# A change to a kernel

A Trainium2 kernel in raw Bass. Each change is traced through the code before it is run; then its result is given, and at the end why.

## The inputs

The reference program's inputs, by name, type and shape:

~~~text
L0_attn_a_x: float32 [1, 2048, 128]
L0_attn_a_Wq: float32 [128, 128]
L0_attn_a_Wk: float32 [128, 128]
L0_attn_a_Wv: float32 [128, 128]
L0_attn_a_Wo: float32 [128, 128]
L0_attn_b_qkv_w: float32 [128, 384]
L0_attn_b_qkv_b: float32 [384]
L0_attn_b_out_w: float32 [128, 128]
L0_attn_b_out_b: float32 [128]
L0_ffn_ln1_g: float32 [128]
L0_ffn_ln1_b: float32 [128]
L0_ffn_Wqkv: float32 [128, 384]
L0_ffn_bqkv: float32 [384]
L0_ffn_Wo: float32 [128, 128]
L0_ffn_bo: float32 [128]
L0_ffn_ln2_g: float32 [128]
L0_ffn_ln2_b: float32 [128]
L0_ffn_gate_w: float32 [128, 8]
L0_ffn_W1: float32 [8, 128, 512]
L0_ffn_b1: float32 [8, 512]
L0_ffn_W2: float32 [8, 512, 128]
L0_ffn_b2: float32 [8, 128]
L0_ffn_rW1: float32 [128, 512]
L0_ffn_rb1: float32 [512]
L0_ffn_rW2: float32 [512, 128]
L0_ffn_rb2: float32 [128]
L0_ffn_coef_w: float32 [128, 2]
L0_ffn_coef_b: float32 [2]
~~~

## The kernel

This version passes the check below. Parts that the changes do not touch are left out, as marked.

~~~python
from contextlib import ExitStack
import concourse.bass as bass
from concourse import mybir
from concourse.alu_op_type import AluOpType as ALU
F32, BF16 = mybir.dt.float32, mybir.dt.bfloat16
ACT = mybir.ActivationFunctionType
AX = mybir.AxisListType
P = 128
T, D, H, DH = 2048, 128, 16, 8
TILES = T // P
CHUNK = 512
CT = CHUNK // P
CHUNKS = T // CHUNK
QUAD = 4
QUADS = H // QUAD
PAIRS = H // 2
SLOT = 64
MCOL = 48
FFN, EXPERTS = 512, 8
NE = EXPERTS + 1
FC = FFN // P
SCALE = DH ** -0.5
MASKED = -1e30
UNIT = 1024
LEAD = 21
NQ = 4
Q_PARTS = (0, 0, 1, 1, 0, 2)
K_PARTS = (0, 1, 0, 1, 2, 0)
# ... lines 29 to 44 left out
    first = [next(i for i, u in enumerate(units) if u[0] == b) for b in range(NQ)]
# ... lines 46 to 66 left out
        sched.append(e)
    return keys, start, steps, len(units), sched[:LEAD + early], sched[LEAD + early:]
def build(nc, x, a_wq, a_wk, a_wv, a_wo, l_wqkv, l_bqkv, l_wo, l_bo, ln1_g, ln1_b, f_wqkv, f_bqkv,
          f_wo, f_bo, ln2_g, ln2_b, gate_w, w1, b1, w2, b2, rw1, rb1, rw2, rb2, coef_w, coef_b, out):
    top = ExitStack()
    def sb(name, cols, dt=F32, parts=P):
        return top.enter_context(nc.sbuf_tensor(name, [parts, cols], dt))
    def sem(name):
        return top.enter_context(nc.semaphore(name))
    made = {}
    def phase_sems(phase, names):
        if phase in made:
            with nc.Block() as block:
                @block.sync
                def _(sp):
                    for h in made[phase].values():
                        sp.sem_clear(h)
        else:
            made[phase] = {n: sem(f"{phase}_{n}") for n in names}
        return made[phase]
    X = sb("X", T)
    U = sb("U", T)
    XH = sb("XH", T)
    QT = sb("QT", TILES * H * SLOT, BF16)
    KT = sb("KT", PAIRS * T, BF16)
    V = sb("V", T)
    AR = sb("AR", 19456)
    W2S = sb("W2S", NE * FC * D)
    IDF = sb("IDF", P)
    IDB = sb("IDB", P, BF16)
    MQK = sb("MQK", P, BF16)
    MKQ = sb("MKQ", P, BF16)
    UPTO = sb("UPTO", P)
    ONES = sb("ONES", P)
    MHALF = sb("MHALF", TILES)
    AW = sb("AW", 4 * D)
    LW = sb("LW", 4 * D)
    FW = sb("FW", 4 * D)
    LB = sb("LB", 4 * D)
    FB = sb("FB", 4 * D)
    GB = sb("GB", 4)
    GC = sb("GC", EXPERTS + 2)
    GCB = sb("GCB", EXPERTS + 2)
    RANK = sb("RANK", EXPERTS)
    B1T = sb("B1T", NE * FC)
    B2S = sb("B2S", D, F32, NE)
    ST6 = sb("ST6", CT * 6)
    MV = sb("MV", CT * 2)
    VE = sb("VE", CT)
    RSTD = sb("RSTD", CT)
    MX = sb("MX", NQ * CT * QUAD * 2)
    NM = sb("NM", 2 * CT * QUAD)
    RC = sb("RC", CT * QUAD)
    PS = top.enter_context(nc.psum_tensor("PS", [P, 8 * 512], F32))
    def bank(i, n=1):
        return PS[:, 512 * i:512 * (i + n)]
    def arena(at, cols, dt=F32):
        words = cols if dt == F32 else cols // 2
        v = AR[:, at:at + words]
        return v if dt == F32 else v.bitcast(dt)
    s_in, s_cst, s_wt, s_wtc = sem("inputs_loaded"), sem("constants_made"), sem("a_weights_turned"), sem("a_weights_kept")
    RAW = arena(0, 4 * D)
    B1R = arena(512, P)
    with nc.Block() as block:
        @block.sync
        def _(sp):
            n = 0
# ... lines 134 to 147 left out
            for dst, src in loads:
                sp.dma_start(dst, src).then_inc(s_in, 16)
                n += 16
            sp.wait_ge(s_in, n)
        n_loads = 1 + 4 + 4 + 4 + 4 + 3 + 2 + 2 + NE
        @block.gpsimd
        def _(pool):
            pool.memset(IDF[:, :], 0.0).then_inc(s_cst, 1)
            pool.memset(ONES[:, :], 1.0).then_inc(s_cst, 1)
            pool.memset(MQK[:, :], 0.0).then_inc(s_cst, 1)
            pool.memset(MKQ[:, :], 0.0).then_inc(s_cst, 1)
            pool.memset(MHALF[:, :], -0.5).then_inc(s_cst, 1)
            pool.memset(GCB[:, 0:EXPERTS], 0.0).then_inc(s_cst, 1)
            for e in range(EXPERTS):
                pool.memset(RANK[:, e:e + 1], float(EXPERTS - e)).then_inc(s_cst, 1)
            pool.wait_ge(s_cst, 6 + EXPERTS)
            pool.affine_select(out=IDF[:, :], in_=IDF[:, :], compare_op=ALU.not_equal, fill=1.0, base=0,
                               pattern=[[-1, P]], channel_multiplier=1).then_inc(s_cst, 1)
            pool.affine_select(out=MQK[:, :], in_=MQK[:, :], compare_op=ALU.is_ge, fill=MASKED, base=0,
                               pattern=[[-1, P]], channel_multiplier=1).then_inc(s_cst, 1)
            pool.affine_select(out=MKQ[:, :], in_=MKQ[:, :], compare_op=ALU.is_ge, fill=MASKED, base=0,
                               pattern=[[1, P]], channel_multiplier=-1).then_inc(s_cst, 1)
            pool.affine_select(out=UPTO[:, :], in_=ONES[:, :], compare_op=ALU.is_ge, fill=0.0, base=0,
                               pattern=[[1, P]], channel_multiplier=-1).then_inc(s_cst, 1)
            pool.wait_ge(s_cst, 10 + EXPERTS)
            pool.tensor_copy(IDB[:, :], IDF[:, :]).then_inc(s_cst, 1)
        @block.tensor
        def _(pe):
            pe.wait_ge(s_cst, 10 + EXPERTS)
            pe.wait_ge(s_in, 16 * n_loads)
            for i in range(4):
                pe.transpose(bank(0)[:, D * i:D * i + D], RAW[:, D * i:D * i + D], IDF[:, :])
            n = NE * FC
            pe.transpose(bank(1)[:, 0:n], B1R[0:n, :], IDF[0:n, 0:n]).then_inc(s_wt, 1)
        @block.scalar
        def _(act):
            act.wait_ge(s_wt, 1)
            act.copy(AW[:, :], bank(0)).then_inc(s_wtc, 1)
            act.copy(B1T[:, :], bank(1)[:, 0:NE * FC]).then_inc(s_wtc, 1)
        @block.vector
        def _(dve):
            dve.memset(QT[:, :].bitcast(F32), 0.0).then_inc(s_wtc, 1)
    def norm_dve(dve, s, c, j, n, src, dst):
        k = n * c + j
        if k:
            dve.wait_ge(s["xh"], CT * k)
        for i in range(CT):
            dve.bn_stats(ST6[:, 6 * i:6 * i + 6], src[:, bass.ds((CT * c + i) * P, P)]).then_inc(s["st"], 1)
        dve.wait_ge(s["st"], CT * k + CT)
        for i in range(CT):
            dve.bn_aggr(MV[:, 2 * i:2 * i + 2], ST6[:, 6 * i:6 * i + 6]).then_inc(s["mv"], 1)
        dve.wait_ge(s["mv"], CT * k + CT)
        dve.wait_ge(s["rstd"], k + 1)
        for i in range(CT):
            dve.tensor_scalar(dst[:, bass.ds((CT * c + i) * P, P)], src[:, bass.ds((CT * c + i) * P, P)],
                              MV[:, 2 * i:2 * i + 1], RSTD[:, i:i + 1], ALU.subtract, ALU.mult).then_inc(s["xh"], 1)
    def norm_pool(pool, s, k):
        pool.wait_ge(s["mv"], CT * k + CT)
        if k:
            pool.wait_ge(s["xh"], CT * k)
        pool.tensor_scalar(VE[:, :], MV[:, :].rearrange("p (t two) -> p t two", two=2)[:, :, 1], 1e-5, None,
                           ALU.add).then_inc(s["ve"], 1)
        pool.wait_ge(s["ve"], k + 1)
        pool.tensor_tensor(RSTD[:, :], VE[:, :], MHALF[:, 0:CT], ALU.pow).then_inc(s["rstd"], 1)
    def prepare(kind):
        s = phase_sems("prepare", ("st", "mv", "ve", "rstd", "xh", "turned", "xt", "qkv", "qk", "v",
                                            "a0", "r1", "a1", "a2", "tok", "ktp", "kte", "e", "ones", "bias"))
        W = {"a": AW, "f": FW, "l": LW}[kind]
        B = {"a": None, "f": FB, "l": LB}[kind]
        norms = 2 if kind == "f" else 1
        KTOK = [arena(4096 * p // 2 * 1, 4096, BF16) for p in range(2)]
        QK = [arena(4096 + 1024 * p, 1024) for p in range(2)]
        R1 = [arena(6144 + 1024 * p, 1024) for p in range(2)]
        A = [[arena(8192 + 512 * (3 * p + i), 1024, BF16) for i in range(3)] for p in range(2)]
        XT = [arena(11264 + 512 * p, 512) for p in range(2)]
        TB = [bank(0), bank(1)]
        G = [bank(2, 3), bank(5, 3)]
        QF = KT[:, :].bitcast(F32)
# ... lines 226 to 393 left out
    def attention(causal):
# ... lines 395 to 398 left out
        PR = [arena(2048 * i, 2048) for i in range(2)]
        QM = [arena(4096 + 512 * b, 1024, BF16) for b in range(NQ)]
        QA = [arena(6144 + 1024 * b, QUAD * CHUNK, BF16) for b in range(NQ)]
        QB = [arena(10240 + 1024 * i, QUAD * CHUNK, BF16) for i in range(2)]
        CTX = arena(12288, 512)
        CN = arena(12800, 512)
        KC = arena(13312, 2 * T, BF16)
        KN = arena(15360, 2 * T, BF16)
        VC = arena(17408, TILES * QUAD * 32)
        parts = [-(-(CT * (b + 1) * P if causal else T) // UNIT) for b in range(NQ)]
        MB = [bank(0, 2), bank(2, 2)]
        SB = [bank(4), bank(5)]
        ACC, MISC = bank(6), bank(7)
# ... lines 412 to 414 left out
        before = {k: sum(j[0] == k for e in lead_in for j in e["jobs"]) for k in ("qa", "qb", "ctx")}
        EV = {"qa": "qae", "qb": "qbe", "ctx": "ctxe"}
# ... lines 417 to 497 left out
        seen_lead, _ = seen_before(lead_in, zero, zero)
        per = {"qa": NQ, "qb": NQ, "ctx": NQ}
        seen_body, seen_end = seen_before(body, before, per)
        def in_quad(e, last):
            keep = lambda x: not (last and x[0])
            return [u for u in e["units"] if keep(u)], [j for j in e["jobs"] if not (last and j[1])]
        def pe_products(pe, g, list_):
            for u, i in list_:
                pe_unit(pe, g, *u, in_next=u[0] == 1, only=i)
# ... lines 507 to 620 left out
        for st, e in enumerate(body):
# ... lines 622 to 650 left out
            pool.tensor_tensor(dst, cn, rc, ALU.mult).then_inc(s["done"], 1)
        with nc.Block() as block:
            @block.sync
            def _(sp):
                sp.dma_start(kv(KN), kv(KT[:, :])[:, 2:4, :]).then_inc(s["kn"], 16)
                with sp.Fori(0, QUADS - 2) as g:
                    sp.wait_ge(s["kc"], g + 2)
                    sp.wait_ge(s["score"], per_quad * (g + 1) + lead_units)
                    sp.dma_start(kv(KN), kv(KT[:, :])[:, bass.ds(2 * g + 4, 2), :]).then_inc(s["kn"], 16)
            @block.gpsimd
            def _(pool):
                pool.sem_inc(s["done"], 1)
                for b in range(NQ):
                    pool_stage(pool, 0, b)
                with pool.Fori(0, QUADS - 1) as g:
                    for b in range(NQ):
                        pool_stage(pool, g + 1, b)
                        pool_context(pool, g, b)
                for b in range(NQ):
                    pool_context(pool, QUADS - 1, b)
# ... lines 671 to 690 left out
            def _(act):
                for name in ("exp", "acc", "ctxe"):
                    act.sem_inc(s[name], 1)
                for e in lead_in:
                    for job in e["jobs"]:
                        act_job(act, 0, *job)
                with act.Fori(0, QUADS - 1) as g:
                    act_body(act, g, False)
                act_body(act, QUADS - 1, True)
            @block.tensor
            def _(pe):
                for name in ("pv", "ctx"):
                    pe.sem_inc(s[name], 1)
                pe.wait_ge(s["kc"], 1)
                pe.wait_ge(s["qset"], NQ + 2)
                for st, e in enumerate(lead_in):
                    for k, job in enumerate(e["jobs"]):
                        pe_job(pe, 0, *job, seen_lead[st][k])
                    for u in e["units"]:
                        pe_unit(pe, 0, *u, in_next=False)
                pe.wait_ge(s["vset"], 2)
                with pe.Fori(0, QUADS - 1) as g:
                    pe_body(pe, g, False)
                pe_body(pe, QUADS - 1, True)
    def project_out(W, dst_of, res):
        s = phase_sems("project", ("t", "te", "o", "oe"))
        CTT = [arena(512 * p, 512) for p in range(2)]
        with nc.Block() as block:
            @block.tensor
            def _(pe):
                def turn(c):
                    if c >= 2:
                        pe.wait_ge(s["te"], c - 1)
                    for i in range(CT):
                        ins = pe.transpose(bank(c % 2)[:, P * i:P * i + P], XH[:, (CT * c + i) * P:(CT * c + i + 1) * P], IDF[:, :])
                    ins.then_inc(s["t"], 1)
                turn(0)
                for c in range(CHUNKS):
                    if c + 1 < CHUNKS:
                        turn(c + 1)
                    pe.wait_ge(s["te"], c + 1)
                    if c >= 2:
                        pe.wait_ge(s["oe"], c - 1)
                    for i in range(CT):
                        ins = pe.matmul(bank(2 + c % 2)[:, P * i:P * i + P], CTT[c % 2][:, P * i:P * i + P], W, start=True, stop=True)
                    ins.then_inc(s["o"], 1)
            @block.scalar
            def _(act):
                for c in range(CHUNKS):
                    act.wait_ge(s["t"], c + 1)
                    if c >= 2:
                        act.wait_ge(s["o"], c - 1)
                    act.copy(CTT[c % 2], bank(c % 2)).then_inc(s["te"], 1)
            @block.vector
            def _(dve):
                for c in range(CHUNKS):
                    dve.wait_ge(s["o"], c + 1)
                    a = slice(CHUNK * c, CHUNK * c + CHUNK)
                    dve.tensor_tensor(dst_of[:, a], bank(2 + c % 2), res[:, a], ALU.add).then_inc(s["oe"], 1)
    def experts():
        s = phase_sems("experts", ("w", "st", "mv", "ve", "rstd", "xh", "t", "xt", "lg", "r", "ex", "sw",
                                            "stt", "sts", "b2", "h", "gelu", "y", "acc", "xx"))
        W1S = QT[:, :].bitcast(F32)
        W1R = arena(0, FFN)
        XTT = KT[:, :].bitcast(F32)[:, 0:T]
        HT = [KT[:, :].bitcast(F32)[:, T + 2048 * i:T + 2048 * (i + 1)] for i in range(2)]
        L = arena(512, TILES * 10)
        EX = arena(768, TILES * 10)
        G1 = arena(1024, TILES * 8)
        R = arena(1280, 16 * TILES)
        SW = arena(2048, TILES * NE)
        SWT = arena(2304, T)
        def w1(e, f):
            if e == EXPERTS:
                return W1R[:, P * f:P * f + P]
            return W1S[:, FFN * e + P * f:FFN * e + P * f + P]
        def v3(a, n):
            return a.rearrange("p (t n) -> p t n", n=n)
        def col(a):
            return a.unsqueeze(2)
        with nc.Block() as block:
            @block.sync
            def _(sp):
                sp.dma_start(W1S.rearrange("p (e f) -> p e f", f=FFN)[:, 0:EXPERTS, :], w1_in.rearrange("e p f -> p e f")).then_inc(s["w"], 16)
                sp.dma_start(W1R, rw1).then_inc(s["w"], 16)
            @block.gpsimd
            def _(pool):
                for c in range(CHUNKS):
                    norm_pool(pool, s, c)
                pool.tensor_tensor(X[:, :], X[:, :], U[:, :], ALU.add).then_inc(s["xx"], 1)
            @block.vector
            def _(dve):
                for c in range(CHUNKS):
                    norm_dve(dve, s, c, 0, 1, U, XH)
                n = [0]
                def then(ins):
                    n[0] += 1
                    ins.then_inc(s["r"], 1)
                    dve.wait_ge(s["r"], n[0])
                r = lambda i: R[:, 16 * i:16 * i + 16]
                dve.wait_ge(s["lg"], TILES)
                then(dve.tensor_tensor(v3(L, 10), v3(bank(4)[:, 0:160], 10), GCB[:, :].unsqueeze(1).to_broadcast([P, TILES, 10]), ALU.add))
                dve.tensor_reduce(r(0), v3(L, 10)[:, :, 0:8], AX.X, ALU.max)
# ... lines 794 to 797 left out
                then(dve.tensor_tensor(v3(G1, 8), v3(G1, 8), RANK[:, :].unsqueeze(1).to_broadcast([P, TILES, 8]), ALU.mult))
                then(dve.tensor_reduce(r(2), v3(G1, 8), AX.X, ALU.max))
                then(dve.tensor_tensor(v3(G1, 8), v3(G1, 8), col(r(2)).to_broadcast([P, TILES, 8]), ALU.is_equal))
                dve.wait_ge(s["ex"], 1)
                dve.tensor_reduce(r(3), v3(EX, 10)[:, :, 0:8], AX.X, ALU.add)
                then(dve.tensor_reduce(r(4), v3(EX, 10)[:, :, 8:10], AX.X, ALU.add))
                dve.reciprocal(r(5), r(3))
                then(dve.reciprocal(r(6), r(4)))
                then(dve.tensor_tensor(r(7), r(5), r(6), ALU.mult))
                then(dve.tensor_tensor(r(8), r(7), v3(EX, 10)[:, :, 8], ALU.mult))
                dve.tensor_tensor(v3(SW, NE)[:, :, 0:8], v3(G1, 8), col(r(8)).to_broadcast([P, TILES, 8]), ALU.mult)
                dve.tensor_tensor(v3(SW, NE)[:, :, 8], r(6), v3(EX, 10)[:, :, 9], ALU.mult).then_inc(s["sw"], 1)
                dve.wait_ge(s["sw"], 1)
                dve.wait_ge(s["xx"], 1)
                for c in range(CHUNKS):
                    dve.wait_ge(s["b2"], c + 1)
                    a = slice(CHUNK * c, CHUNK * c + CHUNK)
                    dve.tensor_tensor(X[:, a], X[:, a], bank(6 + c % 2), ALU.add).then_inc(s["acc"], 1)
                with dve.Fori(0, CHUNKS) as c:
                    for e in range(NE):
                        k = NE * c + e
                        dve.wait_ge(s["y"], 1 + k + 1)
                        dve.wait_ge(s["acc"], CHUNKS + k)
                        for i in range(CT):
                            a = bass.ds((CT * c + i) * P, P)
                            ins = dve.scalar_tensor_tensor(out=X[:, a], in0=bank(6 + e % 2)[:, P * i:P * i + P],
                                                           scalar=SW[:, bass.ds((CT * c + i) * NE + e, 1)], in1=X[:, a],
                                                           op0=ALU.mult, op1=ALU.add)
                        ins.then_inc(s["acc"], 1)
            @block.scalar
            def _(act):
                act.sem_inc(s["gelu"], 1)
                for c in range(CHUNKS):
                    act.wait_ge(s["t"], c + 1)
                    act.activation(XTT[:, CHUNK * c:CHUNK * c + CHUNK], bank(c % 2), ACT.Identity, bias=GB[:, 3:4],
                                   scale=GB[:, 2:3]).then_inc(s["xt"], 1)
                act.wait_ge(s["r"], 3)
                act.activation(EX, EX, ACT.Exp).then_inc(s["ex"], 1)
                for c in range(CHUNKS):
                    act.wait_ge(s["stt"], c + 1)
                    act.copy(SWT[0:NE, CHUNK * c:CHUNK * c + CHUNK], bank(2 + c % 2)[0:NE, :]).then_inc(s["sts"], 1)
                with act.Fori(0, CHUNKS) as c:
                    for e in range(NE):
                        k = NE * c + e
                        act.wait_ge(s["y"], 1 + NE * c + max(e - 1, 0))
                        for f in range(FC):
                            act.wait_ge(s["h"], FC * k + f + 1)
                            act.activation(HT[e % 2][:, CHUNK * f:CHUNK * f + CHUNK], bank(2 + f), ACT.Gelu,
                                           bias=B1T[:, FC * e + f:FC * e + f + 1]).then_inc(s["gelu"], 1)
            @block.tensor
            def _(pe):
                pe.sem_inc(s["y"], 1)
                for c in range(CHUNKS):
                    pe.wait_ge(s["xh"], CT * (c + 1))
                    if c >= 2:
                        pe.wait_ge(s["xt"], c - 1)
                    for i in range(CT):
                        ins = pe.transpose(bank(c % 2)[:, P * i:P * i + P], XH[:, (CT * c + i) * P:(CT * c + i + 1) * P], IDF[:, :])
                    ins.then_inc(s["t"], 1)
                for t in range(TILES):
                    if t % CT == 0:
                        pe.wait_ge(s["xt"], t // CT + 1)
                    pe.matmul(bank(4)[:, 10 * t:10 * t + 10], XTT[:, P * t:P * t + P], GC[:, :], start=True, stop=True).then_inc(s["lg"], 1)
                pe.wait_ge(s["sw"], 1)
                for c in range(CHUNKS):
                    if c >= 2:
                        pe.wait_ge(s["sts"], c - 1)
                    for i in range(CT):
                        t = CT * c + i
                        ins = pe.transpose(bank(2 + c % 2)[0:NE, P * i:P * i + P], SW[:, NE * t:NE * t + NE], IDF[:, :])
                    ins.then_inc(s["stt"], 1)
                for c in range(CHUNKS):
                    pe.wait_ge(s["sts"], c + 1)
                    if c >= 2:
                        pe.wait_ge(s["acc"], c - 1)
                    for i in range(CT):
                        t = CT * c + i
                        ins = pe.matmul(bank(6 + c % 2)[:, P * i:P * i + P], SWT[0:NE, P * t:P * t + P], B2S[:, :], start=True, stop=True)
                    ins.then_inc(s["b2"], 1)
                pe.wait_ge(s["w"], 32)
                pe.wait_ge(s["acc"], CHUNKS)
                def second(c, e):
                    k = NE * c + e
                    pe.wait_ge(s["gelu"], 1 + FC * k + FC)
                    pe.wait_ge(s["acc"], CHUNKS + NE * c + max(e - 1, 0))
                    for i in range(CT):
                        for f in range(FC):
                            ins = pe.matmul(bank(6 + e % 2)[:, P * i:P * i + P], HT[e % 2][:, CHUNK * f + P * i:CHUNK * f + P * i + P],
                                            W2S[:, (FC * e + f) * D:(FC * e + f + 1) * D], start=f == 0, stop=f == FC - 1)
                    ins.then_inc(s["y"], 1)
                with pe.Fori(0, CHUNKS) as c:
                    for e in range(NE):
                        k = NE * c + e
                        for f in range(FC):
                            if e == 0:
                                pe.wait_ge(s["gelu"], 1 + FC * k)
                            else:
                                pe.wait_ge(s["gelu"], 1 + FC * (k - 1) + f + 1)
                            pe.matmul(bank(2 + f), w1(e, f), XTT[:, bass.ds(CHUNK * c, CHUNK)], start=True, stop=True).then_inc(s["h"], 1)
                        if e:
                            second(c, e - 1)
                    second(c, NE - 1)
    w1_in = w1
    def linear_attention():
        s = phase_sems("linear", ("kv", "ks", "c", "prod", "red", "eps", "rcp", "o"))
        N = H * E1 * DH
        QF = KT[:, :].bitcast(F32).rearrange("p (c q i d) -> p c q i d", q=2, i=CT, d=D)
        V1 = QT[:, :].bitcast(F32)[:, 0:TILES * H * E1]
        KV = [arena(1280 * i, N) for i in range(2)]
        KS = [arena(2560 + 1280 * i, N) for i in range(2)]
        PROD = arena(5120, N)
        RED = arena(6400, H * E1)
        DEN = arena(6656, H)
        RDEN = arena(6688, H)
        C = [PS[:, 2048 * i:2048 * i + N] for i in range(2)]
        def hed(a):
            return a.rearrange("p (h e d) -> p h e d", e=E1, d=DH)
        with nc.Block() as block:
            @block.gpsimd
            def _(pool):
                pool.memset(KS[0], 0.0).then_inc(s["ks"], 1)
                for t in range(TILES):
                    i = t % 2
                    k = QF[:, t // CT, 1, t % CT, :].rearrange("p (h d) -> p h d", d=DH).unsqueeze(2).to_broadcast([P, H, E1, DH])
                    v = V1[:, H * E1 * t:H * E1 * (t + 1)].rearrange("p (h e) -> p h e", e=E1).unsqueeze(3).to_broadcast([P, H, E1, DH])
                    if t >= 2:
                        pool.wait_ge(s["c"], t - 1)
                    pool.tensor_tensor(hed(KV[i]), k, v, ALU.mult).then_inc(s["kv"], 1)
                    if t + 1 < TILES:
                        pool.wait_ge(s["kv"], t + 1)
                        if t >= 1:
                            pool.wait_ge(s["c"], t)
                        pool.wait_ge(s["ks"], t + 1)
                        pool.tensor_tensor(KS[1 - i], KS[i], KV[i], ALU.add).then_inc(s["ks"], 1)
            @block.tensor
            def _(pe):
                for t in range(TILES):
                    i = t % 2
                    pe.wait_ge(s["kv"], t + 1)
                    pe.wait_ge(s["ks"], t + 1)
                    if t >= 2:
                        pe.wait_ge(s["prod"], t - 1)
                    for a in range(0, N, 512):
                        b = min(a + 512, N)
                        pe.matmul(C[i][:, a:b], UPTO[:, :], KV[i][:, a:b], start=True, stop=False)
                        ins = pe.matmul(C[i][:, a:b], ONES[:, :], KS[i][:, a:b], start=False, stop=True)
                    ins.then_inc(s["c"], 1)
            @block.vector
            def _(dve):
                for t in range(TILES):
                    i = t % 2
                    q = QF[:, t // CT, 0, t % CT, :].rearrange("p (h d) -> p h d", d=DH).unsqueeze(2).to_broadcast([P, H, E1, DH])
                    dve.wait_ge(s["c"], t + 1)
                    dve.tensor_tensor(hed(PROD), hed(C[i]), q, ALU.mult).then_inc(s["prod"], 1)
                    dve.wait_ge(s["prod"], t + 1)
                    dve.tensor_reduce(RED, PROD.rearrange("p (n d) -> p n d", d=DH), AX.X, ALU.add).then_inc(s["red"], 1)
                    dve.wait_ge(s["red"], t + 1)
                    red = RED.rearrange("p (h e) -> p h e", e=E1)
                    dve.tensor_scalar(DEN, red[:, :, DH], 1e-6, None, ALU.add).then_inc(s["eps"], 1)
                    dve.wait_ge(s["eps"], t + 1)
                    dve.reciprocal(RDEN, DEN).then_inc(s["rcp"], 1)
                    dve.wait_ge(s["rcp"], t + 1)
                    dve.tensor_tensor(XH[:, P * t:P * t + P].rearrange("p (h d) -> p h d", d=DH), red[:, :, 0:DH],
                                      RDEN.unsqueeze(2).to_broadcast([P, H, DH]), ALU.mult).then_inc(s["o"], 1)
    def ffn():
        prepare("f")
        attention(False)
        project_out(FW[:, 3 * D:4 * D], U, U)
        experts()
    def restore_padding(tag):
        done = sem(tag)
        with nc.Block() as block:
            @block.vector
            def _(dve):
                dve.memset(QT[:, :].bitcast(F32), 0.0).then_inc(done, 1)
    prepare("a")
    attention(True)
    project_out(AW[:, 3 * D:4 * D], X, X)
    ffn()
    prepare("l")
    linear_attention()
    project_out(LW[:, 3 * D:4 * D], X, X)
    restore_padding("zero_q")
    ffn()
    s_out = sem("output_stored")
    with nc.Block() as block:
        @block.sync
        def _(sp):
            sp.dma_start(out.rearrange("b (t p) d -> p (b t) d", p=P), X[:, :].rearrange("p (t d) -> p t d", d=D)).then_inc(s_out, 16)
            sp.wait_ge(s_out, 16)
    top.close()
_INS = ["L0_attn_a_x", "L0_attn_a_Wq", "L0_attn_a_Wk", "L0_attn_a_Wv", "L0_attn_a_Wo", "L0_attn_b_qkv_w",
# ... lines 990 to 993 left out
def kernel(**inputs):
# ... lines 995 to 999 left out
    arrays, args = {}, []
    for name in _INS:
        a = _np.ascontiguousarray(inputs[name])
        arrays[f"in_{name}_dram"] = a
        args.append(nc.dram_tensor(f"in_{name}_dram", a.shape, _mybir.dt.from_np(a.dtype), kind="ExternalInput").ap())
    args.append(nc.dram_tensor("out_dram", (1, T, D), F32, kind="ExternalOutput").ap())
    build(nc, *args)
    r = _run(nc, [arrays], core_ids=[0])
    return r.results[0]["out_dram"]
~~~

## The check

Each version is built for the chip and then run in the instruction-level simulator with its race detector on. The run must end, and the outputs must be finite and agree with the reference within bounds. A version can fail by a data race, a semaphore race, a deadlock, NaN or inf, wrong values, a read of memory that it has not written, or a refusal by the build. The simulator fills memory that was never written with NaN and refuses most reads of bytes that still belong to an earlier tile.

## Change 1, to the kernel above

~~~diff
--- before.py
+++ after.py
@@ -3,6 +3,7 @@
 from concourse import mybir
 from concourse.alu_op_type import AluOpType as ALU
 F32, BF16 = mybir.dt.float32, mybir.dt.bfloat16
+I32, U32 = mybir.dt.int32, mybir.dt.uint32
 ACT = mybir.ActivationFunctionType
 AX = mybir.AxisListType
 P = 128
@@ -19,6 +20,7 @@
 FFN, EXPERTS = 512, 8
 NE = EXPERTS + 1
 FC = FFN // P
+SLOT_TILES = (TILES + EXPERTS - 1 + 1) // 2 * 2
 SCALE = DH ** -0.5
 MASKED = -1e30
 UNIT = 1024
@@ -67,7 +69,7 @@
         sched.append(e)
     return keys, start, steps, len(units), sched[:LEAD + early], sched[LEAD + early:]
 def build(nc, x, a_wq, a_wk, a_wv, a_wo, l_wqkv, l_bqkv, l_wo, l_bo, ln1_g, ln1_b, f_wqkv, f_bqkv,
-          f_wo, f_bo, ln2_g, ln2_b, gate_w, w1, b1, w2, b2, rw1, rb1, rw2, rb2, coef_w, coef_b, out):
+          f_wo, f_bo, ln2_g, ln2_b, gate_w, w1, b1, w2, b2, rw1, rb1, rw2, rb2, coef_w, coef_b, out, xs, ys):
     top = ExitStack()
     def sb(name, cols, dt=F32, parts=P):
         return top.enter_context(nc.sbuf_tensor(name, [parts, cols], dt))
@@ -110,6 +112,8 @@
     RANK = sb("RANK", EXPERTS)
     B1T = sb("B1T", NE * FC)
     B2S = sb("B2S", D, F32, NE)
+    NUM = sb("NUM", SLOT_TILES)
+    FULL = sb("FULL", TILES)
     ST6 = sb("ST6", CT * 6)
     MV = sb("MV", CT * 2)
     VE = sb("VE", CT)
@@ -127,6 +131,8 @@
     s_in, s_cst, s_wt, s_wtc = sem("inputs_loaded"), sem("constants_made"), sem("a_weights_turned"), sem("a_weights_kept")
     RAW = arena(0, 4 * D)
     B1R = arena(512, P)
+    ZERO = arena(1024, SLOT_TILES * D)
+    s_zero, s_slots = sem("zeros_made"), sem("slots_zeroed")
     with nc.Block() as block:
         @block.sync
         def _(sp):
@@ -148,7 +154,11 @@
             for dst, src in loads:
                 sp.dma_start(dst, src).then_inc(s_in, 16)
                 n += 16
+            sp.wait_ge(s_zero, 1)
+            sp.dma_start(xs.rearrange("(t p) d -> p t d", p=P), ZERO.rearrange("p (t d) -> p t d", d=D)).then_inc(s_slots, 16)
+            sp.wait_ge(s_slots, 16)
             sp.wait_ge(s_in, n)
+        n_set = 6 + EXPERTS + SLOT_TILES + TILES
         n_loads = 1 + 4 + 4 + 4 + 4 + 3 + 2 + 2 + NE
         @block.gpsimd
         def _(pool):
@@ -160,7 +170,11 @@
             pool.memset(GCB[:, 0:EXPERTS], 0.0).then_inc(s_cst, 1)
             for e in range(EXPERTS):
                 pool.memset(RANK[:, e:e + 1], float(EXPERTS - e)).then_inc(s_cst, 1)
-            pool.wait_ge(s_cst, 6 + EXPERTS)
+            for j in range(SLOT_TILES):
+                pool.memset(NUM[:, j:j + 1], float(j)).then_inc(s_cst, 1)
+            for j in range(TILES):
+                pool.memset(FULL[:, j:j + 1], float(P * j)).then_inc(s_cst, 1)
+            pool.wait_ge(s_cst, n_set)
             pool.affine_select(out=IDF[:, :], in_=IDF[:, :], compare_op=ALU.not_equal, fill=1.0, base=0,
                                pattern=[[-1, P]], channel_multiplier=1).then_inc(s_cst, 1)
             pool.affine_select(out=MQK[:, :], in_=MQK[:, :], compare_op=ALU.is_ge, fill=MASKED, base=0,
@@ -169,11 +183,11 @@
                                pattern=[[1, P]], channel_multiplier=-1).then_inc(s_cst, 1)
             pool.affine_select(out=UPTO[:, :], in_=ONES[:, :], compare_op=ALU.is_ge, fill=0.0, base=0,
                                pattern=[[1, P]], channel_multiplier=-1).then_inc(s_cst, 1)
-            pool.wait_ge(s_cst, 10 + EXPERTS)
+            pool.wait_ge(s_cst, n_set + 4)
             pool.tensor_copy(IDB[:, :], IDF[:, :]).then_inc(s_cst, 1)
         @block.tensor
         def _(pe):
-            pe.wait_ge(s_cst, 10 + EXPERTS)
+            pe.wait_ge(s_cst, n_set + 4)
             pe.wait_ge(s_in, 16 * n_loads)
             for i in range(4):
                 pe.transpose(bank(0)[:, D * i:D * i + D], RAW[:, D * i:D * i + D], IDF[:, :])
@@ -186,6 +200,7 @@
             act.copy(B1T[:, :], bank(1)[:, 0:NE * FC]).then_inc(s_wtc, 1)
         @block.vector
         def _(dve):
+            dve.memset(ZERO, 0.0).then_inc(s_zero, 1)
             dve.memset(QT[:, :].bitcast(F32), 0.0).then_inc(s_wtc, 1)
     def norm_dve(dve, s, c, j, n, src, dst):
         k = n * c + j
@@ -748,36 +763,83 @@
                     a = slice(CHUNK * c, CHUNK * c + CHUNK)
                     dve.tensor_tensor(dst_of[:, a], bank(2 + c % 2), res[:, a], ALU.add).then_inc(s["oe"], 1)
     def experts():
-        s = phase_sems("experts", ("w", "st", "mv", "ve", "rstd", "xh", "t", "xt", "lg", "r", "ex", "sw",
-                                            "stt", "sts", "b2", "h", "gelu", "y", "acc", "xx"))
-        W1S = QT[:, :].bitcast(F32)
-        W1R = arena(0, FFN)
+        s = phase_sems("experts", ("w", "st", "mv", "ve", "rstd", "xh", "t", "xt", "lg", "r", "ex", "sw", "stt", "sts",
+                                   "b2", "h", "gelu", "y", "acc", "xx", "oh", "rank", "slot", "gen", "sent",
+                                   "w1c", "w2c", "ts", "xts", "hs", "gs", "ys", "yse", "stored", *(f"xs{g}" for g in range(SLOT_TILES // CT)), *(f"got{c}" for c in range(CHUNKS))))
+        W1S = QT[:, :].bitcast(F32)[:, 0:EXPERTS * FFN]
         XTT = KT[:, :].bitcast(F32)[:, 0:T]
         HT = [KT[:, :].bitcast(F32)[:, T + 2048 * i:T + 2048 * (i + 1)] for i in range(2)]
+        W1R = arena(0, FFN)
         L = arena(512, TILES * 10)
         EX = arena(768, TILES * 10)
         G1 = arena(1024, TILES * 8)
         R = arena(1280, 16 * TILES)
-        SW = arena(2048, TILES * NE)
-        SWT = arena(2304, T)
-        def w1(e, f):
-            if e == EXPERTS:
-                return W1R[:, P * f:P * f + P]
-            return W1S[:, FFN * e + P * f:FFN * e + P * f + P]
+        SW = arena(1536, TILES * NE)
+        TMP = arena(1792, TILES * 8)
+        PAD = EXPERTS * EXPERTS
+        RS = [arena(2048 + 192 * i, PAD + TILES * 8) for i in range(2)]
+        NT = arena(2432, TILES * 8)
+        END = [arena(2560 + 16 * i, 16) for i in range(2)]
+        CMP = arena(2592, SLOT_TILES * 8)
+        EJ = arena(2784, SLOT_TILES)
+        EI = AR[:, 2816:2816 + SLOT_TILES].bitcast(I32)
+        IDX = AR[:, 2848:2848 + TILES].bitcast(U32)
+        SWT = arena(2880, T)
+        XSS = arena(4928, SLOT_TILES * D)
+        YSS = arena(8000, SLOT_TILES * D)
+        YG = XSS[:, 0:T]
+        XTS = arena(11072, SLOT_TILES * D)
+        W1C = [arena(14144 + 512 * i, FFN) for i in range(2)]
+        W2C = [arena(15168 + 512 * i, FFN) for i in range(2)]
+        HTS = [arena(16192 + 512 * i, FFN) for i in range(2)]
+        B1C = [arena(17216 + 4 * i, FC) for i in range(2)]
         def v3(a, n):
             return a.rearrange("p (t n) -> p t n", n=n)
         def col(a):
             return a.unsqueeze(2)
+        per = CT
+        LOADS = SLOT_TILES // per
+        EARLY = CHUNKS // 2
         with nc.Block() as block:
             @block.sync
             def _(sp):
-                sp.dma_start(W1S.rearrange("p (e f) -> p e f", f=FFN)[:, 0:EXPERTS, :], w1_in.rearrange("e p f -> p e f")).then_inc(s["w"], 16)
+                sp.dma_start(W1S.rearrange("p (e f) -> p e f", f=FFN), w1_in.rearrange("e p f -> p e f")).then_inc(s["w"], 16)
                 sp.dma_start(W1R, rw1).then_inc(s["w"], 16)
+                sp.wait_ge(s["sent"], 16 * TILES)
+                for i in range(LOADS):
+                    sp.dma_start(XSS[:, per * D * i:per * D * (i + 1)].rearrange("p (t d) -> p t d", d=D),
+                                 xs[P * per * i:P * per * (i + 1), :].rearrange("(t p) d -> p t d", p=P)).then_inc(s[f"xs{i}"], 16)
+                with sp.Fori(0, SLOT_TILES) as j:
+                    sp.wait_ge(s["yse"], 2 + j + 1)
+                    sp.dma_start(ys[bass.ds(j * P, P), :], YSS[:, bass.ds(j * D, D)]).then_inc(s["stored"], 16)
+                sp.wait_ge(s["stored"], 16 * SLOT_TILES)
             @block.gpsimd
             def _(pool):
                 for c in range(CHUNKS):
                     norm_pool(pool, s, c)
+                pool.memset(RS[0], 0.0).then_inc(s["oh"], 1)
+                pool.memset(RS[1], 0.0).then_inc(s["oh"], 1)
+                pool.memset(END[0], 0.0).then_inc(s["oh"], 1)
+                pool.memset(END[1], 0.0).then_inc(s["oh"], 1)
                 pool.tensor_tensor(X[:, :], X[:, :], U[:, :], ALU.add).then_inc(s["xx"], 1)
+                pool.wait_ge(s["slot"], 2)
+                for t in range(TILES):
+                    pool.indirect_dma_start(out=xs, out_offset=bass.IndirectOffsetOnAxis(ap=IDX[:, t:t + 1], axis=0),
+                                            in_=XH[:, P * t:P * t + P], in_offset=None).then_inc(s["sent"], 16)
+                with pool.Fori(0, SLOT_TILES // 2) as j2:
+                    for i in range(2):
+                        j = j2 * 2 + i
+                        e = pool.value_load(EI[0:1, bass.ds(j, 1)], min_val=0, max_val=EXPERTS - 1)
+                        pool.wait_ge(s["hs"], j + 1)
+                        pool.wait_ge(s["gs"], j + 1)
+                        pool.tensor_copy(W1C[i], W1S[:, bass.ds(e * FFN, FFN)]).then_inc(s["w1c"], 1)
+                        pool.tensor_copy(B1C[i], B1T[:, bass.ds(e * FC, FC)]).then_inc(s["w1c"], 1)
+                        pool.wait_ge(s["ys"], j + 1)
+                        pool.tensor_copy(W2C[i], W2S[:, bass.ds(e * (FC * D), FC * D)]).then_inc(s["w2c"], 1)
+                pool.wait_ge(s["stored"], 16 * SLOT_TILES)
+                for t in range(TILES):
+                    pool.indirect_dma_start(out=YG[:, P * t:P * t + P], out_offset=None, in_=ys,
+                                            in_offset=bass.IndirectOffsetOnAxis(ap=IDX[:, t:t + 1], axis=0)).then_inc(s[f"got{t // CT}"], 16)
             @block.vector
             def _(dve):
                 for c in range(CHUNKS):
@@ -798,6 +860,16 @@
                 then(dve.tensor_tensor(v3(G1, 8), v3(G1, 8), RANK[:, :].unsqueeze(1).to_broadcast([P, TILES, 8]), ALU.mult))
                 then(dve.tensor_reduce(r(2), v3(G1, 8), AX.X, ALU.max))
                 then(dve.tensor_tensor(v3(G1, 8), v3(G1, 8), col(r(2)).to_broadcast([P, TILES, 8]), ALU.is_equal))
+                dve.wait_ge(s["oh"], 4)
+                now = [v[:, PAD:PAD + TILES * 8] for v in RS]
+                then(dve.tensor_copy(now[0], G1))
+                a, step = 0, 1
+                while step < TILES:
+                    back = RS[a][:, PAD - 8 * step:PAD - 8 * step + TILES * 8]
+                    then(dve.tensor_tensor(now[1 - a], now[a], back, ALU.add))
+                    a, step = 1 - a, 2 * step
+                assert a == 0
+                dve.sem_inc(s["rank"], 1)
                 dve.wait_ge(s["ex"], 1)
                 dve.tensor_reduce(r(3), v3(EX, 10)[:, :, 0:8], AX.X, ALU.add)
                 then(dve.tensor_reduce(r(4), v3(EX, 10)[:, :, 8:10], AX.X, ALU.add))
@@ -807,46 +879,97 @@
                 then(dve.tensor_tensor(r(8), r(7), v3(EX, 10)[:, :, 8], ALU.mult))
                 dve.tensor_tensor(v3(SW, NE)[:, :, 0:8], v3(G1, 8), col(r(8)).to_broadcast([P, TILES, 8]), ALU.mult)
                 dve.tensor_tensor(v3(SW, NE)[:, :, 8], r(6), v3(EX, 10)[:, :, 9], ALU.mult).then_inc(s["sw"], 1)
-                dve.wait_ge(s["sw"], 1)
+                dve.wait_ge(s["rank"], 2)
+                rank, count = bank(5)[:, 0:TILES * 8], bank(5)[:, TILES * 8:TILES * 8 + 8]
+                then(dve.tensor_tensor(v3(NT, TILES), col(count).to_broadcast([P, 8, TILES]),
+                                       FULL[:, 0:TILES].unsqueeze(1).to_broadcast([P, 8, TILES]), ALU.is_gt))
+                then(dve.tensor_reduce(END[0][:, 8:16], v3(NT, TILES), AX.X, ALU.add))
+                for i, step in enumerate((1, 2, 4)):
+                    then(dve.tensor_tensor(END[1 - i % 2][:, 8:16], END[i % 2][:, 8:16], END[i % 2][:, 8 - step:16 - step], ALU.add))
+                then(dve.scalar_tensor_tensor(out=v3(TMP, 8), in0=END[1][:, 7:15].unsqueeze(1).to_broadcast([P, TILES, 8]),
+                                              scalar=float(P), in1=v3(rank, 8), op0=ALU.mult, op1=ALU.add))
+                then(dve.tensor_tensor(TMP, TMP, G1, ALU.mult))
+                then(dve.tensor_reduce(r(9), v3(TMP, 8), AX.X, ALU.add))
+                dve.tensor_scalar(IDX, r(9), -1.0, None, ALU.add).then_inc(s["slot"], 1)
+                then(dve.tensor_tensor(v3(CMP, 8), END[1][:, 8:16].unsqueeze(1).to_broadcast([P, SLOT_TILES, 8]),
+                                       col(NUM[:, 0:SLOT_TILES]).to_broadcast([P, SLOT_TILES, 8]), ALU.is_le))
+                then(dve.tensor_reduce(EJ, v3(CMP, 8), AX.X, ALU.add))
+                dve.tensor_scalar(EI, EJ, float(EXPERTS - 1), None, ALU.min).then_inc(s["slot"], 1)
                 dve.wait_ge(s["xx"], 1)
                 for c in range(CHUNKS):
                     dve.wait_ge(s["b2"], c + 1)
                     a = slice(CHUNK * c, CHUNK * c + CHUNK)
                     dve.tensor_tensor(X[:, a], X[:, a], bank(6 + c % 2), ALU.add).then_inc(s["acc"], 1)
-                with dve.Fori(0, CHUNKS) as c:
-                    for e in range(NE):
-                        k = NE * c + e
-                        dve.wait_ge(s["y"], 1 + k + 1)
-                        dve.wait_ge(s["acc"], CHUNKS + k)
-                        for i in range(CT):
-                            a = bass.ds((CT * c + i) * P, P)
-                            ins = dve.scalar_tensor_tensor(out=X[:, a], in0=bank(6 + e % 2)[:, P * i:P * i + P],
-                                                           scalar=SW[:, bass.ds((CT * c + i) * NE + e, 1)], in1=X[:, a],
-                                                           op0=ALU.mult, op1=ALU.add)
-                        ins.then_inc(s["acc"], 1)
+                def residual(c):
+                    dve.wait_ge(s["y"], c + 1)
+                    dve.wait_ge(s["acc"], CHUNKS)
+                    for i in range(CT):
+                        t = CT * c + i
+                        a = slice(t * P, (t + 1) * P)
+                        ins = dve.scalar_tensor_tensor(out=X[:, a], in0=bank(6 + c % 2)[:, P * i:P * i + P],
+                                                       scalar=SW[:, t * NE + EXPERTS:t * NE + NE], in1=X[:, a],
+                                                       op0=ALU.mult, op1=ALU.add)
+                    ins.then_inc(s["acc"], 1)
+                for c in range(EARLY):
+                    residual(c)
+                dve.sem_inc(s["yse"], 2)
+                with dve.Fori(0, SLOT_TILES // 2) as j2:
+                    for i in range(2):
+                        j = j2 * 2 + i
+                        dve.wait_ge(s["ys"], 2 + j + 1)
+                        dve.tensor_copy(YSS[:, bass.ds(j * D, D)], bank(4 + i)[:, 0:D]).then_inc(s["yse"], 1)
+                for c in range(EARLY, CHUNKS):
+                    residual(c)
+                dve.wait_ge(s["acc"], 2 * CHUNKS)
+                for t in range(TILES):
+                    if t % CT == 0:
+                        dve.wait_ge(s[f"got{t // CT}"], 16 * CT)
+                    a = slice(P * t, P * t + P)
+                    ins = dve.scalar_tensor_tensor(out=X[:, a], in0=YG[:, a], scalar=R[:, 8 * 16 + t:8 * 16 + t + 1], in1=X[:, a],
+                                                   op0=ALU.mult, op1=ALU.add)
+                ins.then_inc(s["acc"], 1)
             @block.scalar
             def _(act):
-                act.sem_inc(s["gelu"], 1)
                 for c in range(CHUNKS):
                     act.wait_ge(s["t"], c + 1)
                     act.activation(XTT[:, CHUNK * c:CHUNK * c + CHUNK], bank(c % 2), ACT.Identity, bias=GB[:, 3:4],
                                    scale=GB[:, 2:3]).then_inc(s["xt"], 1)
                 act.wait_ge(s["r"], 3)
                 act.activation(EX, EX, ACT.Exp).then_inc(s["ex"], 1)
-                for c in range(CHUNKS):
+                def sw_turned(c):
                     act.wait_ge(s["stt"], c + 1)
                     act.copy(SWT[0:NE, CHUNK * c:CHUNK * c + CHUNK], bank(2 + c % 2)[0:NE, :]).then_inc(s["sts"], 1)
-                with act.Fori(0, CHUNKS) as c:
-                    for e in range(NE):
-                        k = NE * c + e
-                        act.wait_ge(s["y"], 1 + NE * c + max(e - 1, 0))
-                        for f in range(FC):
-                            act.wait_ge(s["h"], FC * k + f + 1)
-                            act.activation(HT[e % 2][:, CHUNK * f:CHUNK * f + CHUNK], bank(2 + f), ACT.Gelu,
-                                           bias=B1T[:, FC * e + f:FC * e + f + 1]).then_inc(s["gelu"], 1)
+                for c in range(CHUNKS):
+                    sw_turned(c)
+                def gelu(c):
+                    if c >= 2:
+                        act.wait_ge(s["y"], c - 1)
+                    for f in range(FC):
+                        act.wait_ge(s["h"], FC * c + f + 1)
+                        act.activation(HT[c % 2][:, CHUNK * f:CHUNK * f + CHUNK], bank(2 + f % 2), ACT.Gelu,
+                                       bias=B1T[:, FC * EXPERTS + f:FC * EXPERTS + f + 1]).then_inc(s["gelu"], 1)
+                def gelu_slots(j, i):
+                    act.wait_ge(s["hs"], 2 + j + 1)
+                    act.wait_ge(s["ys"], j + 1)
+                    for f in range(FC):
+                        ins = act.activation(HTS[i][:, P * f:P * f + P], bank(2 + i)[:, P * f:P * f + P], ACT.Gelu, bias=B1C[i][:, f:f + 1])
+                    ins.then_inc(s["gs"], 1)
+                for c in range(EARLY):
+                    gelu(c)
+                act.sem_inc(s["gs"], 2)
+                for g in range(LOADS):
+                    act.wait_ge(s["ts"], g + 1)
+                    act.activation(XTS[:, per * P * g:per * P * (g + 1)], bank(g % 2), ACT.Identity, bias=GB[:, 3:4],
+                                   scale=GB[:, 2:3]).then_inc(s["xts"], 1)
+                with act.Fori(0, SLOT_TILES // 2) as j2:
+                    for i in range(2):
+                        gelu_slots(j2 * 2 + i, i)
+                for c in range(EARLY, CHUNKS):
+                    gelu(c)
             @block.tensor
             def _(pe):
-                pe.sem_inc(s["y"], 1)
+                pe.sem_inc(s["ys"], 2)
+                pe.sem_inc(s["hs"], 2)
                 for c in range(CHUNKS):
                     pe.wait_ge(s["xh"], CT * (c + 1))
                     if c >= 2:
@@ -858,6 +981,12 @@
                     if t % CT == 0:
                         pe.wait_ge(s["xt"], t // CT + 1)
                     pe.matmul(bank(4)[:, 10 * t:10 * t + 10], XTT[:, P * t:P * t + P], GC[:, :], start=True, stop=True).then_inc(s["lg"], 1)
+                pe.wait_ge(s["rank"], 1)
+                done = RS[0]
+                pe.matmul(bank(5)[:, 0:TILES * 8], UPTO[:, :], G1, start=True, stop=False)
+                pe.matmul(bank(5)[:, 0:TILES * 8], ONES[:, :], done[:, PAD - 8:PAD - 8 + TILES * 8], start=False, stop=True)
+                pe.matmul(bank(5)[:, TILES * 8:TILES * 8 + 8], ONES[:, :], done[:, PAD + TILES * 8 - 8:PAD + TILES * 8],
+                          start=True, stop=True).then_inc(s["rank"], 1)
                 pe.wait_ge(s["sw"], 1)
                 for c in range(CHUNKS):
                     if c >= 2:
@@ -875,28 +1004,59 @@
                         ins = pe.matmul(bank(6 + c % 2)[:, P * i:P * i + P], SWT[0:NE, P * t:P * t + P], B2S[:, :], start=True, stop=True)
                     ins.then_inc(s["b2"], 1)
                 pe.wait_ge(s["w"], 32)
-                pe.wait_ge(s["acc"], CHUNKS)
-                def second(c, e):
-                    k = NE * c + e
-                    pe.wait_ge(s["gelu"], 1 + FC * k + FC)
-                    pe.wait_ge(s["acc"], CHUNKS + NE * c + max(e - 1, 0))
+                def first(c):
+                    for f in range(FC):
+                        k = FC * c + f
+                        if k >= 2:
+                            pe.wait_ge(s["gelu"], k - 1)
+                        pe.matmul(bank(2 + f % 2), W1R[:, P * f:P * f + P], XTT[:, CHUNK * c:CHUNK * (c + 1)], start=True, stop=True).then_inc(s["h"], 1)
+                def second(c):
+                    pe.wait_ge(s["gelu"], FC * c + FC)
+                    pe.wait_ge(s["acc"], CHUNKS + max(c - 1, 0))
                     for i in range(CT):
                         for f in range(FC):
-                            ins = pe.matmul(bank(6 + e % 2)[:, P * i:P * i + P], HT[e % 2][:, CHUNK * f + P * i:CHUNK * f + P * i + P],
-                                            W2S[:, (FC * e + f) * D:(FC * e + f + 1) * D], start=f == 0, stop=f == FC - 1)
+                            ins = pe.matmul(bank(6 + c % 2)[:, P * i:P * i + P], HT[c % 2][:, CHUNK * f + P * i:CHUNK * f + P * i + P],
+                                            W2S[:, (FC * EXPERTS + f) * D:(FC * EXPERTS + f + 1) * D], start=f == 0, stop=f == FC - 1)
                     ins.then_inc(s["y"], 1)
-                with pe.Fori(0, CHUNKS) as c:
-                    for e in range(NE):
-                        k = NE * c + e
-                        for f in range(FC):
-                            if e == 0:
-                                pe.wait_ge(s["gelu"], 1 + FC * k)
-                            else:
-                                pe.wait_ge(s["gelu"], 1 + FC * (k - 1) + f + 1)
-                            pe.matmul(bank(2 + f), w1(e, f), XTT[:, bass.ds(CHUNK * c, CHUNK)], start=True, stop=True).then_inc(s["h"], 1)
-                        if e:
-                            second(c, e - 1)
-                    second(c, NE - 1)
+                def hidden(j, i):
+                    pe.wait_ge(s["w1c"], j * 2 + 2)
+                    pe.wait_ge(s["gs"], j + 1)
+                    for f in range(FC):
+                        ins = pe.matmul(bank(2 + i)[:, P * f:P * f + P], W1C[i][:, P * f:P * f + P], XTS[:, bass.ds(j * P, P)], start=True, stop=True)
+                    ins.then_inc(s["hs"], 1)
+                def output(j, i):
+                    pe.wait_ge(s["w2c"], j + 1)
+                    pe.wait_ge(s["gs"], 2 + j + 1)
+                    pe.wait_ge(s["yse"], j + 1)
+                    for f in range(FC):
+                        ins = pe.matmul(bank(4 + i)[:, 0:D], HTS[i][:, P * f:P * f + P], W2C[i][:, P * f:P * f + P], start=f == 0, stop=f == FC - 1)
+                    ins.then_inc(s["ys"], 1)
+                for c in range(EARLY):
+                    first(c)
+                    if c:
+                        second(c - 1)
+                second(EARLY - 1)
+                for g in range(LOADS):
+                    pe.wait_ge(s[f"xs{g}"], 16)
+                    if g >= 2:
+                        pe.wait_ge(s["xts"], g - 1)
+                    for i in range(per):
+                        ins = pe.transpose(bank(g % 2)[:, P * i:P * i + P], XSS[:, (per * g + i) * P:(per * g + i + 1) * P], IDF[:, :])
+                    ins.then_inc(s["ts"], 1)
+                pe.wait_ge(s["xts"], LOADS)
+                hidden(0, 0)
+                with pe.Fori(0, SLOT_TILES // 2 - 1) as j2:
+                    for i in range(2):
+                        hidden(j2 * 2 + i + 1, 1 - i)
+                        output(j2 * 2 + i, i)
+                hidden(SLOT_TILES - 1, 1)
+                output(SLOT_TILES - 2, 0)
+                output(SLOT_TILES - 1, 1)
+                for c in range(EARLY, CHUNKS):
+                    first(c)
+                    if c > EARLY:
+                        second(c - 1)
+                second(CHUNKS - 1)
     w1_in = w1
     def linear_attention():
         s = phase_sems("linear", ("kv", "ks", "c", "prod", "red", "eps", "rcp", "o"))
@@ -1003,6 +1163,7 @@
         arrays[f"in_{name}_dram"] = a
         args.append(nc.dram_tensor(f"in_{name}_dram", a.shape, _mybir.dt.from_np(a.dtype), kind="ExternalInput").ap())
     args.append(nc.dram_tensor("out_dram", (1, T, D), F32, kind="ExternalOutput").ap())
-    build(nc, *args)
+    slots = [nc.dram_tensor(n, (SLOT_TILES * P, D), F32).ap() for n in ("slot_in_dram", "slot_out_dram")]
+    build(nc, *args, *slots)
     r = _run(nc, [arrays], core_ids=[0])
     return r.results[0]["out_dram"]
~~~

### Trace

1. The hunks, in order.
 - Constants: `I32, U32`. `SLOT_TILES = (16+8-1+1)//2*2 = 24`.
 - `build` gains DRAM operands `xs, ys`, each [3072,128], and SBUF `NUM` and `FULL`.
 - Start block: `ZERO = arena(1024, 3072)`, semaphores `s_zero` and `s_slots`, a zero store to `xs`, more memsets, and `n_set` in the waits.
 - `experts()`: new arena map and 24 more semaphores. Tokens are ranked per expert, scattered to `xs`, run as 24 slot tiles with weights copied by Pool, stored to `ys` and gathered into `YG`.
 - The shared expert stays dense: chunks 0–1 before the slots, 2–3 after.
 - `kernel` makes two internal DRAM tensors.

2. Start block. Pool's count before the selects is 6+8+24+16 = 54 = `n_set`. Four selects reach 58, which PE and the `IDB` copy wait for. `ZERO` covers words 1024–4096, clear of `RAW` (0–512) and `B1R` (512–640). DVE's memset raises `s_zero` before the store, and SP waits `s_slots` 16. All 3072 rows of `xs` are therefore written before the block ends.

3. SBUF space. X, U, XH, V 32768; QT 32768; KT 32768; AR 77824; W2S 18432: 194560 bytes. Constant matrices and MHALF 2368; five weight and bias tiles 10240; the remaining small ones about 1648; new 160. The total is about 208976. The Trainium skill's SBUF page leaves about 208 KiB (212992) after the descriptor scratch, so about 4000 bytes remain, enough for small padding.

4. Arena map in `experts`. `R` 1280–1536, `SW` to 1680, `TMP` 1792–1920, `RS` 2048–2432, `NT` to 2560, `END` to 2592, `CMP` to 2784, `EJ` to 2808, `EI` 2816–2840, `IDX` 2848–2864, `SWT` 2880–4928, `XSS` to 8000, `YSS` to 11072, `XTS` to 14144, `W1C` to 15168, `W2C` to 16192, `HTS` to 17216, `B1C` to 17224. Nothing overlaps. Only `YG` aliases `XSS`, on purpose.

5. Ranking. Are the pads of `RS` written? Pool zeroes both and raises `oh` to 4 with `END`; DVE waits 4. Steps 1, 2, 4, 8 read back to column `PAD-64 = 0` and end with `a == 0`, so `RS[0]` is the inclusive prefix PE reads after `rank` 1. `UPTO` gives the inclusive count inside a tile, and `ONES` with the shift by 8 adds earlier tiles. The third matmul starts a new group in bank 5 in other columns, after the first closed. As the PSUM page of the Trainium skill says, `first_mm` clears bits and not data, so the ranks stay. DVE waits `rank` 2, whose second increment comes from PE only.

6. Slot numbers. `NT` counts ceil(count/128) per expert. Steps 1, 2, 4 go END0→1→0→1, reading zeroed pads. `END[1][:, 7:15]` is the exclusive prefix. Index = 128*start + rank − 1. The tile sum is at most 16+7 = 23, so every index is below 3072. `CMP` counts ends ≤ j, clipped at 7. All partitions hold the same counts through `ONES`, so loading `EI[0:1]` is right. `IDX` and `EI` each raise `slot`, and Pool waits 2.

7. Does the removed `dve.wait_ge(s["sw"], 1)` expose `SW`? The residual reads it after `b2`, which follows `sts`, `stt` and PE's own `sw` wait. Covered.

8. Scatter. XH is complete before `slot`. SP waits `sent` 256, the full total of 16 DMAs, so sharing one semaphore hides nothing. Destination rows are distinct given a one-hot `G1`. Each load has its own `xs{g}`. In the second call unused rows hold zeros or older finite rows, and nothing gathers their results.

9. Does Pool read `W1S` before its load lands? Pool has no wait on `w`. Its first copy waits `gs` ≥ 1, and the initial `act.sem_inc(s["gs"], 2)` stands after `gelu(1)`, whose `h` wait needs `first`, after `pe.wait_ge(s["w"], 32)`. The chain covers it. `W2S` and `B1T` are older.

10. That `sem_inc` is a sequencer instruction and could fire before the last early gelu has read banks 2 and 3. PE does not rely on it: `second(1)` waits `gelu` 8 before any `hidden`. Closed.

11. Slot loop by hand.
 - j=0: Pool waits `hs`, `gs`, `ys` ≥ 1, met by the initial 2s. `hidden(0,0)` waits `w1c` 2, covering both W1C and B1C; `hs` becomes 3.
 - First trip: `hidden(1,1)` waits `w1c` 4 and `gs` 2. `output(0,0)` waits `w2c` 1, `gs` 3, `yse` 1.
 - j=10: Pool's `hs` ≥ 11 means hidden(8) done, `gs` ≥ 11 gelu 8, `ys` ≥ 11 output 8. `output(10)` waits `yse` 11, i.e. copy 8. Every double buffer is released two slots back.
 - Last: the loop ends with hidden 22 and output 21; then hidden 23, outputs 22 and 23. `output(23)` needs `gs` 26 and `w2c` 24.

12. Deadlock? `hidden(j+1)` needs Pool to have finished trip j, which needs output(j-2); PE issued that earlier. gelu j needs output j-2, output j needs copy j-2. DVE passes `residual(0)` and `(1)` after `y` 1 and 2, produced before the transposes. No cycle.

13. PSUM. Slot reads alternate banks 2/3 and 4/5, against writes two slots later. The `XSS` transposes use banks 0/1, with `xts` ≥ g-1 for g ≥ 2; the older ACT reads ended at `xt` 4. Bank 5's rank reads precede `slot`, so precede `w2c`. `first(2)` reuses bank 2 after `output(23)` waited for every slot gelu. `second(2)` writes bank 6 with `acc` ≥ 5, i.e. residual 0 done.

14. Dense halves. `first(c)` at k waits `gelu` k-1, covering k-2 in the same bank. `gelu(2)` overwrites HT[0] after `y` 1. The four residuals bring `acc` to 8, which DVE waits before the combine.

15. Store and gather. SP's store j waits `yse` j+3: copy j done. Pool waits `stored` 384, the total, before reading `ys` or overwriting `XSS`. By then the transposes finished, through `xts` 6. Four gathers per `got{c}` give 64, DVE's wait. `R[:,128+t]` is `r(8)`.

16. Legality. Pool's operands are SBUF or DRAM only, and indirect DMAs go out on GpSimd. Each two-input DVE op has at most one PSUM input. `IDX` and `EI` are 4-byte. The semaphore list grows to 44 for this phase, while attention's list is left out. Lines 794–797 and the `experts` parts left out are not judged.

17. Weighing. No fault was found. The riskiest access is Pool's read of `W1S`, closed through `act.sem_inc(s["gs"], 2)` behind `pe.wait_ge(s["w"], 32)`. Next is the set of 16 unordered scatters into `xs`, whose rows are distinct by the index arithmetic. A checker treating each scatter as the whole tensor would be the remaining danger. A pass is forecast.

Verdict before the run: it passes the check (chance of passing: 75 in 100).

### Result

The version failed with a semaphore race.

~~~text
SemaphoreRace: Pool (I-23949) drains, which waits for semaphore $176 experts_sent to reach 512, the software DGE's count for the DMAs it queued on it, but the semaphore is at 256 after being decremented or cleared without a dma_reset: on hardware Pool is still waiting (dma_reset the semaphore before clearing it).
~~~

## Trying a fix

The message says that Pool's drain expects `experts_sent` at 512, while it stands at 256. `ffn()` runs twice. Each call of `experts()` queues `TILES` = 16 scatters from GpSimd at 16 each, 256. On the second call `phase_sems` finds the phase in `made` and clears every handle with `sp.sem_clear(h)`, but the software DGE's own count continues to 512. The change set this off by listing "sent" among names that are reused and cleared. The four `got{c}` semaphores, counted by the gathers, repeat the slip, from 64 to 128 each. A semaphore that GpSimd DMAs increment must not be cleared without a reset if GpSimd DMAs increment it again afterwards. Fresh ones per call keep every wait's number, whereas cumulative waits would alter each count. `s` must become a copy, or `made` would still clear them.

~~~diff
--- before.py
+++ after.py
@@ -763,8 +763,10 @@
                     a = slice(CHUNK * c, CHUNK * c + CHUNK)
                     dve.tensor_tensor(dst_of[:, a], bank(2 + c % 2), res[:, a], ALU.add).then_inc(s["oe"], 1)
-    def experts():
-        s = phase_sems("experts", ("w", "st", "mv", "ve", "rstd", "xh", "t", "xt", "lg", "r", "ex", "sw", "stt", "sts",
-                                   "b2", "h", "gelu", "y", "acc", "xx", "oh", "rank", "slot", "gen", "sent",
-                                   "w1c", "w2c", "ts", "xts", "hs", "gs", "ys", "yse", "stored", *(f"xs{g}" for g in range(SLOT_TILES // CT)), *(f"got{c}" for c in range(CHUNKS))))
+    def experts(tag):
+        s = dict(phase_sems("experts", ("w", "st", "mv", "ve", "rstd", "xh", "t", "xt", "lg", "r", "ex", "sw", "stt", "sts",
+                                        "b2", "h", "gelu", "y", "acc", "xx", "oh", "rank", "slot", "gen",
+                                        "w1c", "w2c", "ts", "xts", "hs", "gs", "ys", "yse", "stored", *(f"xs{g}" for g in range(SLOT_TILES // CT)))))
+        for name in ("sent", *(f"got{c}" for c in range(CHUNKS))):
+            s[name] = sem(f"experts_{tag}_{name}")
         W1S = QT[:, :].bitcast(F32)[:, 0:EXPERTS * FFN]
         XTT = KT[:, :].bitcast(F32)[:, 0:T]
@@ -1120,9 +1122,9 @@
                     dve.tensor_tensor(XH[:, P * t:P * t + P].rearrange("p (h d) -> p h d", d=DH), red[:, :, 0:DH],
                                       RDEN.unsqueeze(2).to_broadcast([P, H, DH]), ALU.mult).then_inc(s["o"], 1)
-    def ffn():
+    def ffn(tag):
         prepare("f")
         attention(False)
         project_out(FW[:, 3 * D:4 * D], U, U)
-        experts()
+        experts(tag)
     def restore_padding(tag):
         done = sem(tag)
@@ -1134,10 +1136,10 @@
     attention(True)
     project_out(AW[:, 3 * D:4 * D], X, X)
-    ffn()
+    ffn("first")
     prepare("l")
     linear_attention()
     project_out(LW[:, 3 * D:4 * D], X, X)
     restore_padding("zero_q")
-    ffn()
+    ffn("second")
     s_out = sem("output_stored")
     with nc.Block() as block:
~~~

Each call now has its own `sent` and `got{c}`, starting at zero and never cleared, so the software DGE's counts match at 256 and 64. The cost is five more semaphores over the two calls; the pool likely has room, though attention's list is left out. The remaining waits keep their values. The first call ran to its end, so the main danger is a fault later in the second call or wrong final values. Chance of passing: 82 in 100.

The patched version passed the check.

The run confirms that per-call semaphores for both Pool loops clear the reported race and leave the values right, in the simulator and not on a chip. The patch cures the fault, adds no wait and gives up no overlap, for five more semaphores; whether they fit was a guess at attention's left-out list, and the build accepted them. The `got{c}` half was never run alone, so its need is unproven. The printed code shows no further Pool-issued DMA to mend.

## Why change 1 failed

The rule that decides the case is the message's own: the software DGE keeps a count of what it queued on a semaphore, and a clear without `dma_reset` lowers the value but not that count. The printed lines of the kernel before the change never met it, because their DMAs go out from SP. In the patched version `xs{g}`, `stored` and `w`, also on SP-issued DMAs, are still cleared between the calls, and it passed.

The message says that Pool would still wait on hardware. That was not run on a chip.

The trace in hindsight. Step 8 went wrong. It closed the scatter with "SP waits `sent` 256, the full total of 16 DMAs", which holds within one call, and took the second call up only for the contents of `xs`. No step visited `phase_sems`, whose printed `sp.sem_clear(h)` meets the second `ffn()`. Step 15 has the same gap for `got{c}`.

Step 16 counts 44 names in the experts phase, and 34 plus 6 `xs` plus 4 `got` agree, but it checked only their number, not their reuse. Step 17 looked for danger in overlapping scatter rows, which the result does not report, and its forecast of a pass was false.

To carry over. When a change puts Pool-issued DMAs on a semaphore, check whether anything clears or decrements that semaphore, such as a phase that runs again: by this message the software DGE's count is not lowered with it unless a `dma_reset` comes first.
